# A change to a kernel

A Trainium2 kernel in raw Bass. Each change is traced through the code before it is run; then its result is given, and at the end why.

## The inputs

From the reference program:

~~~python
kernel_name = 'mk_audio_tower_d1_tok_aud1d768_r4_af593a'
~~~

The reference program's inputs, by name, type and shape:

~~~text
x: float32 [4, 120000]
L0_tok_cw0: float32 [128, 1, 10]
L0_tok_cb0: float32 [128]
L0_tok_gw0: float32 [128]
L0_tok_gb0: float32 [128]
L0_tok_cw1: float32 [128, 128, 3]
L0_tok_cb1: float32 [128]
L0_tok_gw1: float32 [128]
L0_tok_gb1: float32 [128]
L0_tok_cw2: float32 [128, 128, 3]
L0_tok_cb2: float32 [128]
L0_tok_gw2: float32 [128]
L0_tok_gb2: float32 [128]
L0_tok_cw3: float32 [128, 128, 3]
L0_tok_cb3: float32 [128]
L0_tok_gw3: float32 [128]
L0_tok_gb3: float32 [128]
L0_tok_cw4: float32 [128, 128, 3]
L0_tok_cb4: float32 [128]
L0_tok_gw4: float32 [128]
L0_tok_gb4: float32 [128]
L0_tok_cw5: float32 [128, 128, 2]
L0_tok_cb5: float32 [128]
L0_tok_gw5: float32 [128]
L0_tok_gb5: float32 [128]
L0_tok_pw: float32 [192, 128]
L0_tok_pb: float32 [192]
L0_attn_W_Q: float32 [12, 192, 64]
L0_attn_b_Q: float32 [12, 64]
L0_attn_W_K: float32 [12, 192, 64]
L0_attn_b_K: float32 [12, 64]
L0_attn_W_V: float32 [12, 192, 64]
L0_attn_b_V: float32 [12, 64]
L0_attn_W_O: float32 [12, 64, 192]
L0_attn_b_O: float32 [192]
L0_ffn_gate_w: float32 [192, 8]
L0_ffn_gate_b: float32 [8]
L0_ffn_w1: float32 [8, 192, 768]
L0_ffn_b1: float32 [8, 768]
L0_ffn_w2: float32 [8, 768, 192]
L0_ffn_b2: float32 [8, 192]
~~~

## The kernel

This version passes the check below. Parts that the changes do not touch are left out, as marked.

~~~python
from contextlib import ExitStack
import numpy as np
import concourse.bass as bass
from concourse import mybir
BATCH, SAMPLES = 4, 120000
COLS, PITCH = 125, 126
ROWS = [192, 96, 48, 24, 12, 6]
CONV_LAYERS, CH, GROUP = 6, 128, 4
TAPS0, STRIDE0 = 10, 5
PER_COL = SAMPLES // COLS
SUB, NBLK = 6, 32
WIN = STRIDE0 * (SUB - 1) + TAPS0
WSCALE = 64.0
BLK_STEP = SUB * STRIDE0
D, HEADS, DH, EXPERTS, FF = 192, 12, 64, 8, 768
D1 = D - 128
PAIRS = HEADS // 2
TOK = ROWS[5] * COLS
SEQ = TOK - 1
TT = -(-TOK // 128)
LASTM = TOK - 128 * (TT - 1)
TILES = BATCH * TT
SLOT_TILES = (BATCH * SEQ + EXPERTS * 127) // 128
ROW = 2 * D + 1
NO_TOKEN = 1 << 20
EPS = 1e-5
SCALE = DH ** -0.5
MASKED = -1.0e5
ACT_ENGINE, DVE_ENGINE, EXP = "act", "dve", "exp"
P_SCALE = 1024.0
def tile_rows(i):
    return LASTM if i == TT - 1 else 128
def tower_jobs():
    jobs = []
# ... lines 35 to 48 left out
            cut = (3, 3) if layer == 5 else (2, 2) if r == 0 else (4, 4) if ROWS[layer] - r > 8 else (4,)
            jobs.append(("conv", (layer, r, cut), (ACT_ENGINE,)))
            r += sum(cut)
        jobs.append(("group", (layer,), (DVE_ENGINE,)))
    jobs += [("embed", (0,), (DVE_ENGINE,)), ("embed", (1,), (DVE_ENGINE,))]
    jobs += [("xtr", (0,), (DVE_ENGINE,)), ("xtr", (1,), (ACT_ENGINE,)), ("xtr", (2,), (DVE_ENGINE,))]
    jobs += [("q", (), (ACT_ENGINE,)), ("k", (), (ACT_ENGINE,))]
    jobs += [("s", (k,), (EXP,)) for k in range(2)]
    return jobs + value_jobs()
def value_jobs():
    return [("v", (half,), (ACT_ENGINE, DVE_ENGINE)) for half in range(2)]
PROBS = 3
TILE_ORDER = (1, 5, 2, 4, 3, 0)
Z_COLS = ((0, 512), (512, TOK))
STEPS = 2 * TT
def pair_jobs(last):
    both = (ACT_ENGINE, DVE_ENGINE)
    jobs = []
    for k in range(STEPS):
        ahead = k + 2
        if ahead < STEPS:
            jobs.append(("s", (ahead,), (EXP,)))
        elif ahead == STEPS + 1 and not last:
            jobs.append(("s", (STEPS,), (EXP,)))
        if k in (TT - 1, TT) and not last:
            jobs.append(("q" if k == TT - 1 else "k", (), (ACT_ENGINE,)))
        if k % TT == TT - 2:
            jobs.append(("z", (k // TT, 1), both))
        if k == TT:
            jobs.append(("z", (0, 0), both))
        jobs.append(("pt", (k,), both))
    if not last:
        jobs.append(("s", (STEPS + 1,), (EXP,)))
    jobs.append(("z", (1, 0), both))
    return jobs if last else jobs + value_jobs()
def samples_jobs():
    return [("xt", (0,), (DVE_ENGINE,)), ("xt", (1,), (DVE_ENGINE,)), ("gram", (), (DVE_ENGINE,)),
            ("taps", (), (DVE_ENGINE,)), ("chan", (), (DVE_ENGINE,)), ("group", (0,), (DVE_ENGINE,))]
def post_jobs():
    jobs = [("wo", (0,), (DVE_ENGINE,)), ("wo", (1,), (DVE_ENGINE,))]
    xt0, xt1, gram, taps, chan, group = samples_jobs()
    jobs += [xt0, xt1, gram, ("tr", (0,), (DVE_ENGINE,)), ("tr", (1,), (ACT_ENGINE,)), taps,
             chan, ("gate", (), (DVE_ENGINE,)), group]
    return jobs
def setup_jobs():
    jobs = [("cwt", (l,), (DVE_ENGINE,)) for l in range(1, CONV_LAYERS)]
    jobs += [("cw0t", (), (ACT_ENGINE,)), ("pwt", (), (ACT_ENGINE,))] + samples_jobs()
    jobs.append(("bias", (), (DVE_ENGINE,)))
    return jobs + [("pad", (), (ACT_ENGINE,))] * (-len(jobs) % 4)
SETUP, TOWER, PAIR, LAST_PAIR, POST, MOE = range(6)
JOBS = {SETUP: setup_jobs(), TOWER: tower_jobs(), PAIR: pair_jobs(False), LAST_PAIR: pair_jobs(True),
        POST: post_jobs()}
def ring_length(phase):
    return len(JOBS[phase])
# ... lines 103 to 105 left out
PHASES = (SETUP, TOWER, PAIR, LAST_PAIR, POST)
RING0 = {SETUP: 0, TOWER: 0, PAIR: ring_length(TOWER), LAST_PAIR: ring_length(TOWER),
         POST: ring_length(TOWER) + ring_length(LAST_PAIR)}
def slot_of(phase, n):
    return RING0[phase] + n
def readers(phase, engine):
    return sum(engine in job[2] for job in JOBS[phase])
NORM_CHUNKS = {1: [5, 4] + [8] * 10 + [7], 2: [5, 4] + [8] * 4 + [7], 3: [5, 4, 8, 7], 4: [6, 6], 5: [6]}
SPLITS = [(0, d) for d in range(24)] + [(l, c) for l in range(1, 5) for c in range(len(NORM_CHUNKS[l]))]
STAGES = 4
COUNTS = {
# ... lines 117 to 147 left out
def split_unit_of(layer, row):
    if layer == 0:
        return (0, 3 * (row // 24) + 2)
    return (layer, next(c for c in range(len(NORM_CHUNKS[layer])) if row < sum(NORM_CHUNKS[layer][:c + 1])))
def at(sem, phase, k, b=None, pr=None):
    setup, *each = COUNTS[sem]
    tower, pair, last_pair, post = each
    before_last = tower + (PAIRS - 1) * pair
    if phase == SETUP:
        return k
    period = before_last + last_pair + post
    if phase == MOE:
        return setup + BATCH * period + k
    base = b * period + setup
    if phase == PAIR:
        return base + pr * pair + (tower + k) if pair else base + (tower + k)
    return base + ({TOWER: 0, LAST_PAIR: before_last, POST: before_last + last_pair}[phase] + k)
def act_order(phase):
    order, held = [], []
    for n, (kind, args, who) in enumerate(JOBS[phase]):
        if EXP in who and phase != TOWER:
            held.append(n)
        elif ACT_ENGINE in who or EXP in who:
            order.append(n)
            if kind == "pt":
                order += held
                held = []
    return order + held
ACT_ORDER = {f: act_order(f) for f in PHASES}
def freed(phase, engine, n):
    if engine == ACT_ENGINE:
        order = ACT_ORDER[phase]
        n = max((m for m in order if m <= n), key=order.index)
        return sum(ACT_ENGINE in JOBS[phase][m][2] for m in order[:order.index(n) + 1])
    return sum(engine in job[2] for job in JOBS[phase][:n + 1])
def norm_chunk_of(layer, row):
    before = sum(len(NORM_CHUNKS[i]) for i in range(1, layer))
    edge = 0
    for n, rows in enumerate(NORM_CHUNKS[layer]):
        edge += rows
        if row < edge:
            return before + n + 1
def job_index(phase, kind, args):
    return next(n for n, job in enumerate(JOBS[phase]) if job[0] == kind and job[1] == args)
def exp_done(phase, k):
    return k + 1 if phase == TOWER else k - 1
def transposed_before(phase, k):
    if k < 0:
        return job_index(PAIR, "pt", (k + STEPS,)) + 1 - len(JOBS[PAIR])
    return job_index(phase, "pt", (k,)) + 1
def audio_tower(nc, ins, out):
    fp32, fp16, bf16, i32 = mybir.dt.float32, mybir.dt.float16, mybir.dt.bfloat16, mybir.dt.int32
    ALU, ACT, AX = mybir.AluOpType, mybir.ActivationFunctionType, mybir.AxisListType
    h1_dram = nc.dram_tensor("h1_scratch", (TILES, 128, D), fp32, kind="Internal").ap()
    x2_dram = nc.dram_tensor("x2_scratch", (TILES, 128, D), fp32, kind="Internal").ap()
    slot_dram = nc.dram_tensor("slot_scratch", (SLOT_TILES * 128, ROW), fp32, kind="Internal").ap()
    ctx = ExitStack()
    with ctx:
        def sb(name, shape, dt=fp32):
            return ctx.enter_context(nc.sbuf_tensor(name, shape, dt))
        def sem(name):
            return ctx.enter_context(nc.semaphore(name))
# ... lines 210 to 254 left out
        rinv = sb("rinv", [128, STEPS])
# ... lines 256 to 263 left out
        STAGE = 8 * PITCH
        ARENA = H0 + Y1 + STAGES * STAGE
        arena = sb("arena", [128, ARENA])
        stage = arena[:, H0 + Y1:ARENA].rearrange("p (s n) -> p s n", s=STAGES)
        def rows_at(first, layer):
            return arena[:, first:first + (ROWS[layer] + 1) * PITCH]
# ... lines 270 to 277 left out
        def take(n):
            a = arena[:, cursor[0]:cursor[0] + n]
            cursor[0] += n
            return a
# ... lines 282 to 299 left out
        probt = take(TT * TOK).bitcast(fp16).rearrange("p (a c t) -> p a c t", a=2, c=TT)
# ... lines 301 to 314 left out
        before = take(128)
# ... lines 316 to 345 left out
        ps = ctx.enter_context(nc.psum_tensor("ps", [128, 8 * 512], fp32))
        def slot(n):
            return ps[:, (n % 4) * 1024:(n % 4 + 1) * 1024]
        def bank(n, i):
            return ps[:, (n % 4) * 1024 + 512 * i:(n % 4) * 1024 + 512 * i + 512]
        S = {name: sem(name) for name in COUNTS}
# ... lines 352 to 372 left out
        N_CONSTS = 15
        N_MOE_CONSTS = 12
        block = ctx.enter_context(nc.Block())
        def wait(eng, name, phase, k, b=None, pr=None):
            assert at(name, phase, k, 0, 0) > 0, (name, phase, k)
            eng.wait_ge(S[name], at(name, phase, k, b, pr))
        def first_layer_rows(a, piece):
            j, i = piece // 3, piece % 3
            rows = a[:, 24 * j * PITCH:24 * (j + 1) * PITCH].rearrange("p (k m c) -> p m k c", m=SUB, c=PITCH)
            return rows[:, 2 * i:2 * i + 2, :, :]
        def split_views(layer, piece):
            if layer == 0:
                src = stage[:, piece % STAGES, :].rearrange("p (m k c) -> p m k c", m=2, c=PITCH)
                return src, first_layer_rows(hs[0][0], piece), first_layer_rows(hs[0][1], piece)
            r = sum(NORM_CHUNKS[layer][:piece])
            cut = slice(r * PITCH, (r + NORM_CHUNKS[layer][piece]) * PITCH)
            return ys[layer][:, cut], hs[layer][0][:, cut], hs[layer][1][:, cut]
# ... lines 390 to 392 left out
            def load(dst, src, loaded=params_loaded):
                sp.dma_start(dst, src, allow_slow_non_contiguous=True).then_inc(loaded, 16)
                n_dmas[loaded] += 1
            def col(a):
                return a.rearrange("(p a) -> p a", a=1)
# ... lines 398 to 415 left out
            def load_pair(pr):
                for n, name in enumerate("QKV"):
                    w = ins[f"L0_attn_W_{name}"].rearrange("(a h) d m -> a d h m", h=2)
                    for buf, rows in ((wqkv0, (0, 128)), (wqkv1[0:D1], (128, D)), (wqkv1[D1:128], (128, D))):
                        if isinstance(pr, int):
                            src = w[pr, rows[0]:rows[1], :, :]
                        else:
                            src = w[bass.ds(pr, 1), rows[0]:rows[1], :, :].rearrange("a d h m -> (a d) h m")
                        sp.dma_start(buf[:, n, :].rearrange("p (h m) -> p h m", h=2), src
                                     ).then_inc(S["w_loaded"], 16)
            def stack_heads(phase, b, pr=None):
                wait(sp, "parts_ready", phase, 1, b, pr)
                for hh in range(2):
                    if hh == 1 and phase == PAIR:
                        wait(sp, "ps_full", phase, job_index(phase, "s", (STEPS - 1,)) + 1, b, pr)
                    rows = slice(DH * hh, DH * hh + DH)
                    for part in range(2):
                        half = slice(DH * part, DH * part + DH)
                        sp.dma_start(q_stack[half, hh, :], q_parts[rows, part, :]
                                     ).then_inc(S[f"head{hh}_stacked"], 16)
                        sp.dma_start(k_stack[half, hh, :, :], k_parts[rows, :, :]
                                     ).then_inc(S[f"head{hh}_stacked"], 16)
# ... lines 438 to 445 left out
            def store_tokens(b):
                wait(sp, "h1_ready", POST, 1, b)
                for src, dst in ((h, h1_dram), (xn, x2_dram)):
                    full = dst[bass.ds(b * TT, TT - 1), :, :].rearrange("t p d -> p t d")
                    sp.dma_start(full, src[:, 0:TT - 1, :]).then_inc(S["scratch_stored"], 16)
                    last = dst[bass.ds(b * TT + TT - 1, 1), 0:LASTM, :].rearrange("t p d -> p t d")
                    sp.dma_start(last, src[0:LASTM, TT - 1:TT, :]).then_inc(S["scratch_stored"], 16)
# ... lines 453 to 466 left out
            def load_experts(some):
                for e in some:
                    sp.dma_start(w1b[0:D1, e, :], ins["L0_ffn_w1"][e, 128:D, :]).then_inc(experts_loaded, 16)
                    sp.dma_start(w2[:, e, :, :], ins["L0_ffn_w2"][e, :, :].rearrange("(c p) d -> p c d", p=128)
                                 ).then_inc(experts_loaded, 16)
# ... lines 472 to 497 left out
            def load_x(i, par, first=False):
                j = i * 2 + par
                if not first:
                    sp.wait_ge(xt_full, j - 1)
                sp.dma_start(xtile[par], slot_dram[bass.ds(j * 128, 128), 0:D]).then_inc(xtile_loaded[par], 16)
            def load_rest(i, par, first=False):
                j = i * 2 + par
                if not first:
                    sp.wait_ge(out_scattered[par], i * 16)
                    sp.wait_ge(scatter_begun[par], i)
                sp.dma_start(rest[par], slot_dram[bass.ds(j * 128, 128), D:ROW]).then_inc(rest_loaded[par], 16)
# ... lines 509 to 527 left out
        def _(pool):
            steps = [0]
            def const(ins_, wait_last=True):
                steps[0] += 1
                ins_.then_inc(consts_ready, 1)
                if wait_last:
                    pool.wait_ge(consts_ready, steps[0])
# ... lines 535 to 554 left out
            def load_samples(b):
                x = ins["x"][b:b + 1, :] if isinstance(b, int) else ins["x"][bass.ds(b, 1), :]
                rows = x.rearrange("a (p n) -> (a p) n", n=PER_COL)
                pool.dma_start(xa[0:COLS, 0:PER_COL], rows).then_inc(S["x_loaded"], 16)
                pool.dma_start(xa[0:COLS - 1, PER_COL:PER_COL + STRIDE0], rows[1:COLS, 0:STRIDE0]
                               ).then_inc(S["x_loaded"], 16)
            def split_weights(phase, b=None, pr=None):
                wait(pool, "w_loaded", phase, 144 if phase == SETUP else 0, b, pr)
                if phase != SETUP:
                    wait(pool, "ps_full", phase, job_index(phase, "v", (1,)) + 1, b, pr)
                times = wscale_col[:, :].unsqueeze(2).to_broadcast([128, 3, 128])
                g.tensor_tensor(w0_parts[:, 0, :, :], wqkv0[:, :, :], times, ALU.mult)
                g.tensor_tensor(w1_high[:, :, :], wqkv1[:, :, :], times, ALU.mult)
                g.tensor_tensor(wqkv0[:, :, :], wqkv0[:, :, :], times, ALU.mult)
                g.tensor_tensor(wqkv1[:, :, :], wqkv1[:, :, :], times, ALU.mult).then_inc(S["w_step"], 1)
                wait(pool, "w_step", phase, 1, b, pr)
                g.tensor_tensor(w0_parts[:, 1, :, :], wqkv0[:, :, :], w0_parts[:, 0, :, :], ALU.subtract)
                g.tensor_tensor(w1_low[0:D1, :, :], wqkv1[0:D1, :, :], w1_high[0:D1, :, :], ALU.subtract
                                ).then_inc(S["w_split"], 1)
            def group_rstd(phase, k, b=None):
                wait(pool, "var_ready", phase, k, b)
                g.tensor_tensor(tmp[:, 2:3], tmp[:, 1:2], neg_half[:, 0:1], ALU.pow).then_inc(S["rstd_ready"], 1)
            def split_next(b, pr):
                wait(pool, "head1_stacked", PAIR, 0, b, pr)
                once = ones_col[:, :].to_broadcast([128, TOK])
                for kind, full, parts in (("q", q_full, q_parts), ("k", k_full, k_parts)):
                    wait(pool, "act_freed", PAIR, freed(PAIR, ACT_ENGINE, job_index(PAIR, kind, ())), b, pr)
                    g.tensor_tensor(parts[:, 0, :], full, once, ALU.mult).then_inc(S[f"{kind}_high"], 1)
                    wait(pool, f"{kind}_high", PAIR, 1, b, pr)
                    last = g.tensor_tensor(parts[:, 1, :], full, parts[:, 0, :], ALU.subtract)
                last.then_inc(S["parts_ready"], 1)
# ... lines 586 to 589 left out
            with pool.Fori(0, BATCH) as b:
                wait(pool, "x_split", TOWER, 0, b)
                wait(pool, "ps_full", TOWER, 0, b)
                load_samples((b + 1) & (BATCH - 1))
                for n in range(1, CONV_LAYERS):
# ... lines 595 to 604 left out
                group_rstd(POST, 2, b)
            wait(pool, "ps_full", MOE, 0)
            wait(pool, "scratch_stored", MOE, 0)
            pool.wait_ge(slots_cleared, 16)
            steps[0] = 0
            def moe_const(ins_):
                steps[0] += 1
                ins_.then_inc(moe_consts, 1)
                pool.wait_ge(moe_consts, steps[0])
# ... lines 614 to 638 left out
            def scatter_out(i, par):
                j = i * 2 + par
                pool.wait_ge(rest_loaded[par], i * 16 + 16)
                pool.wait_ge(y_taken, j + 1)
                g.tensor_tensor(carry[:, par:par + 1], ones_col[:, :], ones_col[:, :], ALU.mult
                                ).then_inc(scatter_begun[par], 1)
                pool.indirect_dma_start(out=out.rearrange("b s d -> (b s) d"),
                                        out_offset=bass.IndirectOffsetOnAxis(
                                            ap=rest[par][:, D:D + 1].bitcast(mybir.dt.uint32), axis=0),
                                        in_=out_tile[par], in_offset=None, bounds_check=BATCH * SEQ - 1,
                                        oob_is_err=False).then_inc(out_scattered[par], 16)
            with pool.Fori(0, SLOT_TILES // 2) as i:
                scatter_out(i, 0)
                scatter_out(i, 1)
            scatter_out(SLOT_TILES // 2, 0)
        @block.scalar
        def _(act):
            a = nc.scalar
            def jobs_of(phase):
                for n in ACT_ORDER[phase]:
                    kind, args, who = JOBS[phase][n]
                    yield slot_of(phase, n), n, kind, args
            for g, n, kind, args in jobs_of(SETUP):
                wait(act, "ps_full", SETUP, n + 1)
                if kind == "cw0t":
                    src = bank(g, 0).bitcast(fp16)[0:3 * WIN, 0:SUB * CH].rearrange("p (m c) -> p m c", m=SUB)
                    a.activation(cw0f[:, :], bank(g, 1)[0:TAPS0, 0:CH], ACT.Copy)
                    a.activation(cw0t[:, :, :], src, ACT.Copy).then_inc(S["act_freed"], 1)
                elif kind == "pwt":
                    a.activation(pwt[:, :], bank(g, 0)[:, 0:D], ACT.Copy).then_inc(S["act_freed"], 1)
                else:
                    a.activation(spare[:, n + 10:n + 11], bank(g, 0)[:, 0:1], ACT.Copy).then_inc(S["act_freed"], 1)
            def normalise(layer, b):
                wait(act, "affine_ready", TOWER, layer, b)
                r = 0
                for rows in NORM_CHUNKS[layer]:
                    src = ys[layer][:, r * PITCH:(r + rows) * PITCH]
                    dst = src
                    if layer == 5:
                        src = src.rearrange("p (r c) -> p r c", c=PITCH)[:, :, 0:COLS]
                        dst = h5t.rearrange("p (c r) -> p r c", r=rows)
                    a.activation(dst, src, ACT.Gelu_apprx_tanh, bias=affine[:, 1:2], scale=affine[:, 0:1]
                                 ).then_inc(S["norm_done"], 1)
                    r += rows
            def attention_job(phase, g, n, kind, args, b, pr=None):
                if kind == "s":
                    (k,) = args
                    i, k_ = TILE_ORDER[k % TT], k % STEPS
                    m = tile_rows(i)
                    if phase != TOWER:
                        wait(act, "ps_full", phase, transposed_before(phase, k - PROBS), b, pr)
                    wait(act, "smax_done", phase, exp_done(phase, k), b, pr)
                    a.activation(prob[k % PROBS][0:m, 0:128 * i + m], slot(g)[0:m, 0:128 * i + m], ACT.Exp,
                                 bias=nmax[0:m, k_:k_ + 1], accum_out=rsum[0:m, k_:k_ + 1]
                                 ).then_inc(S["exp_done"], 1)
                    return
                wait(act, "ps_full", phase, n + 1, b, pr)
                if kind in ("q", "k"):
                    if phase == PAIR:
                        wait(act, "parts_ready", phase, 0, b, pr)
                    dst, w = (q_parts, 0) if kind == "q" else (k_parts, 1)
                    src = slot(g).rearrange("p (k n) -> p k n", k=2)[:, :, 0:TOK // 2]
                    bias = bqkv[:, w, 0:1] if phase == TOWER else bqkv[:, w, bass.ds(pr + 1, 1)]
                    full = q_full if kind == "q" else k_full
                    unscale = (SCALE if kind == "q" else 1.0) / WSCALE
                    if phase == TOWER:
                        a.activation(dst[:, 0, :].rearrange("p (k n) -> p k n", k=2), src, ACT.Identity, bias=bias,
                                     scale=unscale)
                    a.activation(full.rearrange("p (k n) -> p k n", k=2), src, ACT.Identity, bias=bias,
                                 scale=unscale).then_inc(S["act_freed"], 1)
                elif kind == "v":
                    (half,) = args
                    src = slot(g)[:, 0:384].rearrange("p (t h c) -> p t h c", t=3, h=2)
                    a.activation(v_parts[:, 3 * half:3 * half + 3, :, 0:DH], src, ACT.Copy, scale=1.0 / WSCALE
                                 ).then_inc(S["act_freed"], 1)
                elif kind == "pt":
                    (k,) = args
                    i = TILE_ORDER[k % TT]
                    m = tile_rows(i)
                    src = slot(g).rearrange("p (t c) -> p t c", c=128)
                    a.activation(probt[:, 0, 0:i + 1, 128 * i:128 * i + m], src[:, 0:i + 1, 0:m], ACT.Copy
                                 ).then_inc(S["act_freed"], 1)
                else:
                    assert kind == "z"
                    hh, half = args
                    lo, hi = Z_COLS[half]
                    before = freed(phase, DVE_ENGINE, job_index(phase, "z", (0, half))) if hh else 0
                    wait(act, "dve_freed", phase, before, b, pr)
                    a.activation(z_low[0:DH, lo:hi], slot(g)[DH:128, 0:hi - lo], ACT.Copy, scale=1.0 / P_SCALE
                                 ).then_inc(S["act_freed"], 1)
            act.wait_ge(params_loaded, 16 * n_dmas[params_loaded])
            act.wait_ge(q_bias_scaled, 1)
            with act.Fori(0, BATCH) as b:
                layer = 0
                for g, n, kind, args in jobs_of(TOWER):
                    if kind == "conv":
                        if args[0] > 1 and args[1] == 0:
                            normalise(args[0] - 1, b)
                        layer, r, cut = args
                        wait(act, "ps_full", TOWER, n + 1, b)
                        rows = cut[0]
                        dst = ys[layer][:, r * PITCH:(r + sum(cut)) * PITCH]
                        src = slot(g).rearrange("p (k n) -> p k n", k=2)[:, 0:len(cut), 0:rows * PITCH]
                        a.activation(dst.rearrange("p (k n) -> p k n", k=len(cut)), src, ACT.Identity,
                                     scale=1.0 / WSCALE).then_inc(S["act_freed"], 1)
                    elif kind == "conv0":
                        j, i = args
                        if args == (0, 0):
                            wait(act, "affine_ready", TOWER, 0, b)
                            wait(act, "scratch_stored", TOWER, 0, b)
                        wait(act, "ps_full", TOWER, n + 1, b)
                        piece = 3 * j + i
                        if piece >= STAGES:
                            had_it = (0, piece - STAGES)
                            wait(act, "hi_done", TOWER, SPLITS.index(had_it) + 1, b)
                            wait(act, "lo_done", TOWER, SPLITS.index(had_it) + 1, b)
                        src = slot(g).rearrange("p (m n) -> p m n", m=2)[:, :, 0:4 * PITCH]
                        a.activation(stage[:, piece % STAGES, :].rearrange("p (m n) -> p m n", m=2), src,
                                     ACT.Gelu_apprx_tanh,
                                     bias=affine[:, 1:2], scale=affine[:, 0:1]).then_inc(S["act_freed"], 1)
                    elif kind in ("q", "k", "v", "s"):
                        attention_job(TOWER, g, n, kind, args, b)
                    else:
                        assert kind == "xtr"
                        if layer == 5:
                            normalise(5, b)
                            layer = None
                        wait(act, "ps_full", TOWER, n + 1, b)
                        a.activation(xt_parts[:, args[0], :], bank(g, 0).bitcast(fp16)[:, 0:TOK], ACT.Copy
                                     ).then_inc(S["act_freed"], 1)
                with act.Fori(0, PAIRS - 1) as pr:
                    for g, n, kind, args in jobs_of(PAIR):
# ... lines 771 to 773 left out
                for g, n, kind, args in jobs_of(POST):
                    wait(act, "ps_full", POST, n + 1, b)
                    a.activation(xnt1[0:D1, 0:TOK], slot(g)[0:D1, 0:TOK], ACT.Copy).then_inc(S["act_freed"], 1)
            def take_hidden(j, par):
                act.wait_ge(hid_full, j + 1)
                src = slot(1 + par).rearrange("p (k n) -> p k n", k=2)[:, :, 0:FF // 2]
                a.activation(hid[par].rearrange("p (k n) -> p k n", k=2), src, ACT.Gelu).then_inc(hid_taken, 1)
            def take_hidt_end(j, par):
                act.wait_ge(hidt_full, j + 1)
                a.activation(hidt[par][:, 4:6, :], bank(1 + par, 1)[:, 0:256].rearrange("p (c t) -> p c t", c=2),
                             ACT.Copy).then_inc(hidt_taken_act, 1)
            with act.Fori(0, SLOT_TILES // 2) as i:
                take_hidden(i * 2, 0)
# ... lines 787 to 792 left out
        def _(dve):
            v = nc.vector
            state = {"phase": SETUP, "n": 0, "b": None, "pr": None}
            def enter(phase, b=None, pr=None):
                state.update(phase=phase, n=0, b=b, pr=pr)
            def step(ins_):
                state["n"] += 1
                ins_.then_inc(S["dve_step"], 1)
                dve.wait_ge(S["dve_step"], at("dve_step", state["phase"], state["n"], state["b"], state["pr"]))
            def carry_wait():
                v.memset(spare[:, 3:4], 0.0)
            def leave():
                index = PHASES.index(state["phase"])
                assert state["n"] == COUNTS["dve_step"][index], (index, state["n"])
# ... lines 807 to 828 left out
            for n, (kind, args, who) in enumerate(JOBS[SETUP]):
                if kind != "cwt":
                    continue
                wait(dve, "ps_full", SETUP, n + 1)
                (l,) = args
                taps = 2 if l == 5 else 3
                src = bank(n, 0)[:, 0:taps * CH].rearrange("p (k c) -> p k c", k=taps)
                step(v.tensor_scalar(cwt[l][:, 0, :, :], src, WSCALE, None, ALU.mult))
                v.scalar_tensor_tensor(out=cwt[l][:, 1, :, :], in0=src, scalar=WSCALE, in1=cwt[l][:, 0, :, :],
                                       op0=ALU.mult, op1=ALU.subtract).then_inc(S["dve_freed"], 1)
            def group_stats(layer, pieces, b):
                step(last_bn[0])
                carry_wait()
                step(v.bn_aggr(mv[:, :], bn[:, 0:pieces, :].rearrange("p n s -> p (n s)")))
                step(v.tensor_tensor(ms[:, 0:1], mv[:, 0:1], channel_par[:, 0, layer:layer + 1], ALU.add))
                v.scalar_tensor_tensor(out=ms[:, 1:2], in0=ms[:, 0:1], scalar=ms[:, 0:1], in1=mv[:, 1:2],
                                       op0=ALU.mult, op1=ALU.add).then_inc(S["channel_stats"], 1)
            def group_affine(phase, layer, g, n, b=None):
                wait(dve, "ps_full", phase, n + 1, b)
                ins_ = v.tensor_copy(gm[:, :], bank(g, 0)[:, 0:2])
                ins_.then_inc(S["dve_freed"], 1)
                dve.wait_ge(S["dve_freed"], at("dve_freed", phase, freed(phase, DVE_ENGINE, n), b))
                step(v.scalar_tensor_tensor(out=tmp[:, 0:1], in0=gm[:, 0:1], scalar=gm[:, 0:1], in1=gm[:, 1:2],
                                            op0=ALU.mult, op1=ALU.subtract))
# ... lines 853 to 863 left out
            def token_stats(tiles):
                for i in tiles:
                    m = tile_rows(i)
                    last = v.bn_stats(bn[0:m, i, :], h[0:m, i, :])
                return last
# ... lines 869 to 892 left out
            def take_token_rows(g, part, in1, last_inc=True):
                if part == 0:
                    for k in range(2):
                        last = v.tensor_tensor(h[:, 2 * k:2 * k + 2, :],
                                               bank(g, k)[:, 0:2 * D].rearrange("p (t d) -> p t d", t=2),
                                               in1(2 * k, 2, 128), ALU.add)
                else:
                    v.tensor_tensor(h[:, 4, :], bank(g, 0)[:, 0:D], in1(4, 1, 128), ALU.add)
                    last = v.tensor_tensor(h[0:LASTM, 5, :], bank(g, 0)[0:LASTM, D:2 * D], in1(5, 1, LASTM),
                                           ALU.add)
                last.then_inc(S["dve_freed"], 1)
            def halo(layer, b):
                r = ROWS[layer] * PITCH
                high, low = hs[layer]
                v.tensor_copy(high[:, r:r + PITCH], high[:, 1:1 + PITCH])
                v.tensor_copy(low[:, r:r + PITCH], low[:, 1:1 + PITCH]).then_inc(S["halo_done"], 1)
            def split(unit, b):
                src, high, low = split_views(*unit)
                n = SPLITS.index(unit) + 1
                v.tensor_copy(high, src).then_inc(S["hi_done"], 1)
                dve.wait_ge(S["hi_done"], at("hi_done", TOWER, n, b))
                v.tensor_tensor(low, src, high, ALU.subtract).then_inc(S["lo_done"], 1)
            def wait_split(unit, b):
                wait(dve, "hi_done", TOWER, SPLITS.index(unit) + 1, b)
                wait(dve, "lo_done", TOWER, SPLITS.index(unit) + 1, b)
            def normalise_rows(phase, k, b, pr=None):
                i = TILE_ORDER[k % TT]
                m = tile_rows(i)
                wait(dve, "exp_done", phase, exp_done(phase, k), b, pr)
                v.reciprocal(rinv[0:m, k:k + 1], rsum[0:m, k:k + 1]).then_inc(S["rinv_ready"], 1)
                wait(dve, "rinv_ready", phase, k + 1, b, pr)
                rows = prob[k % PROBS][0:m, 0:128 * i + m]
                v.tensor_scalar(rows, rows, rinv[0:m, k:k + 1], P_SCALE, ALU.mult, ALU.mult).then_inc(S["p_ready"], 1)
            def pair_of_heads(phase, b, pr=None):
                normalise_rows(phase, 0, b, pr)
                for n, (kind, args, who) in enumerate(JOBS[phase]):
                    if kind == "s" and 2 <= args[0] < STEPS:
                        normalise_rows(phase, args[0] - 1, b, pr)
                    if kind == "pt" and args[0] == STEPS - 2:
                        normalise_rows(phase, STEPS - 1, b, pr)
                    if DVE_ENGINE in who or kind == "s":
                        attention_job(phase, n, kind, args, b, pr)
            def attention_job(phase, n, kind, args, b, pr=None):
                g = slot_of(phase, n)
                wait(dve, "ps_full", phase, n + 1, b, pr)
                if kind in ("q", "k"):
                    wait(dve, "act_freed", phase, freed(phase, ACT_ENGINE, n), b, pr)
                    full, dst = (q_full, q_parts) if kind == "q" else (k_full, k_parts)
                    last = v.tensor_tensor(dst[:, 1, :], full, dst[:, 0, :], ALU.subtract)
                    if kind == "k":
                        last.then_inc(S["parts_ready"], 1)
                elif kind == "s":
                    (k,) = args
                    i, k_ = TILE_ORDER[k % TT], k % STEPS
                    m = tile_rows(i)
                    v.reduce_max(nmax[0:m, k_:k_ + 1], slot(g)[0:m, 0:128 * i + m], AX.X, negate=True
                                 ).then_inc(S["smax_done"], 1)
                elif kind == "v":
                    (half,) = args
                    wait(dve, "act_freed", phase, freed(phase, ACT_ENGINE, n), b, pr)
                    src = slot(g)[:, 0:384].rearrange("p (t h c) -> p t h c", t=3, h=2)
                    mine = v_parts[:, 3 * half:3 * half + 3, :, :]
                    v.scalar_tensor_tensor(out=mine[:, :, :, DH:128], in0=src, scalar=1.0 / WSCALE,
                                           in1=mine[:, :, :, 0:DH], op0=ALU.mult, op1=ALU.subtract
                                           ).then_inc(S["dve_freed"], 1)
                elif kind == "pt":
                    (k,) = args
                    i = TILE_ORDER[k % TT]
                    m = tile_rows(i)
                    wait(dve, "act_freed", phase, freed(phase, ACT_ENGINE, n), b, pr)
                    src = slot(g).rearrange("p (t c) -> p t c", c=128)
                    mine = probt[:, :, 0:i + 1, 128 * i:128 * i + m]
                    v.tensor_tensor(mine[:, 1, :, :], src[:, 0:i + 1, 0:m], mine[:, 0, :, :], ALU.subtract
                                    ).then_inc(S["dve_freed"], 1)
                else:
                    assert kind == "z"
                    hh, half = args
                    lo, hi = Z_COLS[half]
                    wait(dve, "act_freed", phase, freed(phase, ACT_ENGINE, n), b, pr)
                    rows = zt[DH * hh:DH * hh + DH, :, lo:hi]
                    dst = rows[:, PAIRS - 1, :] if pr is None else rows[:, bass.ds(pr, 1), :].rearrange("p a t -> p (a t)")
                    v.scalar_tensor_tensor(out=dst, in0=slot(g)[0:DH, 0:hi - lo], scalar=1.0 / P_SCALE,
                                           in1=z_low[0:DH, lo:hi], op0=ALU.mult, op1=ALU.add
                                           ).then_inc(S["dve_freed"], 1)
            last_bn = [None]
            def split_samples(phase, b=None):
                wait(dve, "x_loaded", phase, 32 if phase == SETUP else 0, b)
                main = xa[:, 0:PER_COL].rearrange("p (n k) -> p n k", k=BLK_STEP)
                tail = xa[:, BLK_STEP:BLK_STEP + PER_COL].rearrange("p (n k) -> p n k", k=BLK_STEP)[:, :, 0:WIN - BLK_STEP]
                v.tensor_copy(xstack[:, :, 0:BLK_STEP], main)
                step(v.tensor_copy(xstack[:, :, BLK_STEP:WIN], tail))
                v.tensor_tensor(xstack[:, :, WIN:WIN + BLK_STEP], main, xstack[:, :, 0:BLK_STEP], ALU.subtract)
                v.tensor_tensor(xstack[:, :, WIN + BLK_STEP:2 * WIN], tail, xstack[:, :, BLK_STEP:WIN], ALU.subtract)
                v.tensor_copy(xstack[:, :, 2 * WIN:3 * WIN], xstack[:, :, 0:WIN]).then_inc(S["x_split"], 1)
            def samples_job(phase, n, b=None):
                kind, args, _ = JOBS[phase][n]
                g = slot_of(phase, n)
                if kind == "xt":
                    (i,) = args
                    wait(dve, "ps_full", phase, n + 1, b)
                    half = NBLK // 2
                    src = slot(g).bitcast(fp16)[0:3 * WIN, :].rearrange("p (k n) -> p k n", k=2)[:, :, 0:8 * PITCH]
                    dst = xt[:, half * i:half * i + half, :].rearrange("p (k n) c -> p k (n c)", k=2)
                    v.tensor_copy(dst, src).then_inc(S["dve_freed"], 1)
                elif kind in ("gram", "taps"):
                    wait(dve, "ps_full", phase, n + 1, b)
                    dst, m = (gram, WIN) if kind == "gram" else (tap_sums, TAPS0)
                    v.tensor_copy(dst[:, 0:m], bank(g, 0)[0:m, 0:m])
                    v.tensor_copy(dst[:, m:m + 1], bank(g, 1)[0:m, 0:1]).then_inc(S["dve_freed"], 1)
                elif kind == "chan":
                    wait(dve, "ps_full", phase, n + 1, b)
                    count = float(COLS * ROWS[0] - 1)
                    bias = channel_par[:, 0, 0:1]
                    v.tensor_scalar(ms[:, 0:1], bank(g, 0)[:, TAPS0:TAPS0 + 1], 1.0 / count, bias, ALU.mult,
                                    ALU.add)
                    v.tensor_tensor(quad[:, :], bank(g, 0)[:, 0:TAPS0], cw0n[:, :], ALU.mult
                                    ).then_inc(S["dve_freed"], 1)
                    dve.wait_ge(S["dve_freed"], at("dve_freed", phase, freed(phase, DVE_ENGINE, n), b))
                    step(v.reduce_sum(mv[:, 0:1], quad[:, :], AX.X))
                    step(v.scalar_tensor_tensor(out=tmp[:, 0:1], in0=ms[:, 0:1], scalar=2.0, in1=bias,
# ... lines 1013 to 1021 left out
            dve.wait_ge(params_loaded, 16 * n_dmas[params_loaded])
            v.tensor_scalar(bqkv[:, 0, :], bqkv[:, 0, :], SCALE, None, ALU.mult).then_inc(q_bias_scaled, 1)
            for p in range(PAIRS):
                last = v.tensor_copy(v_bias[:, p, :], bqkv[:, 2, p:p + 1].to_broadcast([128, 128]))
            last.then_inc(v_bias_spread, 1)
            for n, (kind, args, who) in enumerate(JOBS[SETUP]):
                if kind in ("xt", "gram", "taps", "chan", "group"):
                    samples_job(SETUP, n)
                elif kind == "bias":
                    wait(dve, "ps_full", SETUP, n + 1)
                    v.tensor_tensor(bo_b[:, :], bo_b[:, :], bank(n, 0)[:, 0:D], ALU.add).then_inc(S["dve_freed"], 1)
            leave()
            with dve.Fori(0, BATCH) as b:
                enter(TOWER, b)
                pieces = 0
                for n, (kind, args, who) in enumerate(JOBS[TOWER]):
                    g = n
                    if kind == "conv0":
                        wait(dve, "act_freed", TOWER, freed(TOWER, ACT_ENGINE, n), b)
                        split((0, 3 * args[0] + args[1]), b)
                    elif kind == "group":
# ... lines 1043 to 1055 left out
                    elif kind == "conv":
                        layer, r, cut = args
                        if layer == 1 and r == 0:
                            wait_split((0, 0), b)
                            halo(0, b)
                        wait(dve, "act_freed", TOWER, freed(TOWER, ACT_ENGINE, n), b)
                        rows = ys[layer].rearrange("p (r c) -> p r c", c=PITCH)
                        for c in cut:
# ... lines 1064 to 1071 left out
                    elif kind == "embed":
                        wait(dve, "ps_full", TOWER, n + 1, b)
                        take_token_rows(g, args[0], lambda i, k, m: pb_b[0:m, :] if k == 1 else
                                        pb_b[:, :].unsqueeze(1).to_broadcast([128, 2, D]))
                        dve.wait_ge(S["dve_freed"], at("dve_freed", TOWER, freed(TOWER, DVE_ENGINE, n), b))
                        if args[0] == 0:
                            token_stats(range(4))
# ... lines 1079 to 1118 left out
                        v.tensor_copy(xnt0[:, 0:TOK], slot(g)[:, 0:TOK]).then_inc(S["dve_freed"], 1)
# ... lines 1120 to 1138 left out
                        v.tensor_copy(spare[:, 4 + n:5 + n], bank(g, 0)[:, 0:1]).then_inc(S["dve_freed"], 1)
                leave()
            total = [0]
            def chain(ins_):
                total[0] += 1
                ins_.then_inc(S["dve_step"], 1)
                dve.wait_ge(S["dve_step"], at("dve_step", MOE, total[0]))
# ... lines 1146 to 1171 left out
            def take_xt(j, par):
                dve.wait_ge(xt_full, j + 1)
                v.tensor_copy(xe0[par], bank(0, par)[:, 0:128])
                v.tensor_copy(xe1[par][0:D1, :], bank(0, par)[0:D1, 128:256]).then_inc(xt_taken, 1)
            def take_hidt(j, par):
                dve.wait_ge(hidt_full, j + 1)
                v.tensor_copy(hidt[par][:, 0:4, :], bank(1 + par, 0).rearrange("p (c t) -> p c t", c=4)
                              ).then_inc(hidt_taken_dve, 1)
            def take_y(i, par, first=False):
                j = i * 2 + par
                dve.wait_ge(y_full, j + 1)
                dve.wait_ge(rest_loaded[par], i * 16 + 16)
                if not first:
                    dve.wait_ge(out_scattered[par], i * 16)
                v.tensor_tensor(out_tile[par], bank(3, par)[:, 0:D], rest[par][:, 0:D], ALU.add
                                ).then_inc(y_taken, 1)
            def two_tiles(i, first=False, last=False):
                j = i * 2
                take_hidt(j, 0)
                take_xt(j + 2, 0)
                if not last:
                    take_xt(j + 3, 1)
                take_hidt(j + 1, 1)
                take_y(i, 0, first)
                take_y(i, 1, first)
# ... lines 1197 to 1225 left out
            def carry_wait(g):
                t.transpose(bank(g, 0)[:, 384:512], ident[:, :], ident[:, :])
# ... lines 1228 to 1230 left out
                def before(n):
                    kinds = ["xt", "gram", "taps", "chan", "group"]
                    return job_index(phase, kinds[kinds.index(kind) - 1], ())
# ... lines 1234 to 1303 left out
            def token_transposes(g, part):
                for i in range(TT):
                    m = tile_rows(i)
                    if part == 0:
                        last = t.transpose(slot(g)[:, 128 * i:128 * i + m], xn[0:m, i, 0:128], ident[0:m, 0:m])
                    else:
                        last = t.transpose(slot(g)[0:D1, 128 * i:128 * i + m], xn[0:m, i, 128:D], ident[0:m, 0:m])
                return last
            def projection_terms(w, cols):
                x_high, x_low, x_rest = (xt_parts[:, a, cols] for a in range(3))
                return [(w0_parts[:, 0, w, :], x_high), (w0_parts[:, 0, w, :], x_low),
                        (w0_parts[:, 1, w, :], x_high), (w1_high[:, w, :], x_rest),
                        (w1_low[:, w, :], x_rest)]
# ... lines 1317 to 1490 left out
            def make_xt(i, par):
                pe.wait_ge(xtile_loaded[par], i * 16 + 16)
                t.transpose(bank(0, par)[:, 0:128], xtile[par][:, 0:128], ident[:, :])
                t.transpose(bank(0, par)[0:D1, 128:256], xtile[par][:, 128:D], ident[:, :]).then_inc(xt_full, 1)
# ... lines 1495 to 1507 left out
            def make_hidt(j, par):
                pe.wait_ge(hid_taken, j + 1)
                for c in range(FF // 128):
                    last = t.transpose(slot(1 + par)[:, 128 * c:128 * c + 128], hid[par][:, 128 * c:128 * c + 128],
                                       ident[:, :])
                last.then_inc(hidt_full, 1)
            def make_y(e, j, par, first=False):
                pe.wait_ge(hidt_taken_dve, j + 1)
                pe.wait_ge(hidt_taken_act, j + 1)
                if not first:
                    pe.wait_ge(y_taken, j - 1)
                dst = bank(3, par)[:, 0:D]
                for c in range(FF // 128):
                    w = w2[:, bass.ds(e, 1), c, :].rearrange("p a d -> p (a d)")
                    t.matmul(dst, hidt[par][:, c, :], w, start=c == 0, stop=False)
                t.matmul(dst, ones[0:1, :], b2[0:1, bass.ds(e, 1), :].rearrange("p a d -> p (a d)"), start=False,
                         stop=True).then_inc(y_full, 1)
            def expert_of(j):
                return pe.value_load(tile_expert[0:1, bass.ds(j, 1)] if not isinstance(j, int)
                                     else tile_expert[0:1, j:j + 1], min_val=0, max_val=EXPERTS - 1)
            def two_tiles(i, first=False, last=False):
                j = i * 2
                experts = [expert_of(j), expert_of(j + 1)]
                make_hidden(experts[0], j, 0, first)
                make_hidden(experts[1], j + 1, 1, first)
                make_hidt(j, 0)
                make_xt(i + 1, 0)
                if not last:
                    make_xt(i + 1, 1)
                make_hidt(j + 1, 1)
                make_y(experts[0], j, 0, first)
                make_y(experts[1], j + 1, 1, first)
# ... lines 1540 to 1552 left out
_INS = (["x"] + [f"L0_tok_{p}{l}" for l in range(CONV_LAYERS) for p in ("cw", "cb", "gw", "gb")]
        + ["L0_tok_pw", "L0_tok_pb"] + [f"L0_attn_{p}_{q}" for q in "QKVO" for p in ("W", "b")]
        + ["L0_ffn_gate_w", "L0_ffn_gate_b", "L0_ffn_w1", "L0_ffn_b1", "L0_ffn_w2", "L0_ffn_b2"])
def kernel(**inputs):
# ... lines 1557 to 1559 left out
    arrays, args = {}, {}
    for name in _INS:
        a = np.ascontiguousarray(inputs[name])
        arrays[f"in_{name}"] = a
        args[name] = nc.dram_tensor(f"in_{name}", a.shape, mybir.dt.from_np(a.dtype), kind="ExternalInput").ap()
    out = nc.dram_tensor("out", (BATCH, SEQ, D), mybir.dt.float32, kind="ExternalOutput").ap()
# ... lines 1566 to 1569 left out
~~~

## The check

Each version is built for the chip and then run in the instruction-level simulator with its race detector on. The run must end, and the outputs must be finite and agree with the reference within bounds. A version can fail by a data race, a semaphore race, a deadlock, NaN or inf, wrong values, a read of memory that it has not written, or a refusal by the build. The simulator fills memory that was never written with NaN and refuses most reads of bytes that still belong to an earlier tile. The race detector takes semaphore waits and drains, with what follows from them, as order. Queue order serves between TensorE's matmuls and transposes, except in the row-tile case below; on another engine it does not order a compute instruction's write after an earlier compute instruction's read, whatever the distance. It also counts as data races, when nothing orders them, two engines on one PSUM bank and 32-partition quadrant, reads included; two matmuls from different row tiles of one tiling mode into one bank and quadrant; and two Pool instructions in which different Q7 cores both read or both write the same 16 partitions, the cores being counted from each operand's start partition. A wait on an engine's compute instruction covers its earlier compute instructions. Most reads of SBUF or PSUM bytes last written under another tensor's name are refused, padding included.

## Change 1, to the kernel above

~~~diff
--- before.py
+++ after.py
@@ -58,7 +58,7 @@
 def value_jobs():
     return [("v", (half,), (ACT_ENGINE, DVE_ENGINE)) for half in range(2)]
 PROBS = 3
-TILE_ORDER = (1, 5, 2, 4, 3, 0)
+TILE_ORDER = (5, 1, 4, 2, 3, 0)
 Z_COLS = ((0, 512), (512, TOK))
 STEPS = 2 * TT
 def pair_jobs(last):
@@ -72,15 +72,15 @@
             jobs.append(("s", (STEPS,), (EXP,)))
         if k in (TT - 1, TT) and not last:
             jobs.append(("q" if k == TT - 1 else "k", (), (ACT_ENGINE,)))
-        if k % TT == TT - 2:
+        jobs.append(("pt", (k,), both))
+        if k % TT == TT - 3:
             jobs.append(("z", (k // TT, 1), both))
         if k == TT:
             jobs.append(("z", (0, 0), both))
-        jobs.append(("pt", (k,), both))
     if not last:
         jobs.append(("s", (STEPS + 1,), (EXP,)))
-    jobs.append(("z", (1, 0), both))
-    return jobs if last else jobs + value_jobs()
+        jobs += value_jobs()
+    return jobs + [("z", (1, 0), both)]
 def samples_jobs():
     return [("xt", (0,), (DVE_ENGINE,)), ("xt", (1,), (DVE_ENGINE,)), ("gram", (), (DVE_ENGINE,)),
             ("taps", (), (DVE_ENGINE,)), ("chan", (), (DVE_ENGINE,)), ("group", (0,), (DVE_ENGINE,))]
@@ -162,23 +162,30 @@
     if phase == PAIR:
         return base + pr * pair + (tower + k) if pair else base + (tower + k)
     return base + ({TOWER: 0, LAST_PAIR: before_last, POST: before_last + last_pair}[phase] + k)
-def act_order(phase):
-    order, held = [], []
+def engine_order(phase, engine):
+    order, scores, sums = [], [], []
     for n, (kind, args, who) in enumerate(JOBS[phase]):
-        if EXP in who and phase != TOWER:
-            held.append(n)
-        elif ACT_ENGINE in who or EXP in who:
+        if phase not in (PAIR, LAST_PAIR):
+            if engine in who or EXP in who:
+                order.append(n)
+        elif kind == "s" and engine == ACT_ENGINE:
+            scores.append(n)
+        elif kind == "z":
+            sums.append(n)
+        elif engine in who or EXP in who:
+            if kind == "v":
+                order += scores
+                scores = []
             order.append(n)
             if kind == "pt":
-                order += held
-                held = []
-    return order + held
-ACT_ORDER = {f: act_order(f) for f in PHASES}
+                order += sums + scores
+                scores, sums = [], []
+    return order + scores + sums
+ORDER = {(f, engine): engine_order(f, engine) for f in PHASES for engine in (ACT_ENGINE, DVE_ENGINE)}
 def freed(phase, engine, n):
-    if engine == ACT_ENGINE:
-        order = ACT_ORDER[phase]
-        n = max((m for m in order if m <= n), key=order.index)
-        return sum(ACT_ENGINE in JOBS[phase][m][2] for m in order[:order.index(n) + 1])
+    if engine != EXP and phase in (PAIR, LAST_PAIR):
+        order = ORDER[phase, engine]
+        return sum(engine in JOBS[phase][m][2] for m in order[:order.index(n) + 1])
     return sum(engine in job[2] for job in JOBS[phase][:n + 1])
 def norm_chunk_of(layer, row):
     before = sum(len(NORM_CHUNKS[i]) for i in range(1, layer))
@@ -655,7 +662,7 @@
         def _(act):
             a = nc.scalar
             def jobs_of(phase):
-                for n in ACT_ORDER[phase]:
+                for n in ORDER[phase, ACT_ENGINE]:
                     kind, args, who = JOBS[phase][n]
                     yield slot_of(phase, n), n, kind, args
             for g, n, kind, args in jobs_of(SETUP):
@@ -708,6 +715,8 @@
                                  scale=unscale).then_inc(S["act_freed"], 1)
                 elif kind == "v":
                     (half,) = args
+                    if phase == PAIR:
+                        wait(act, "ps_full", phase, job_index(phase, "z", (1, 0)) + 1, b, pr)
                     src = slot(g)[:, 0:384].rearrange("p (t h c) -> p t h c", t=3, h=2)
                     a.activation(v_parts[:, 3 * half:3 * half + 3, :, 0:DH], src, ACT.Copy, scale=1.0 / WSCALE
                                  ).then_inc(S["act_freed"], 1)
@@ -716,8 +725,8 @@
                     i = TILE_ORDER[k % TT]
                     m = tile_rows(i)
                     src = slot(g).rearrange("p (t c) -> p t c", c=128)
-                    a.activation(probt[:, 0, 0:i + 1, 128 * i:128 * i + m], src[:, 0:i + 1, 0:m], ACT.Copy
-                                 ).then_inc(S["act_freed"], 1)
+                    a.activation(probt[:, 0, 0:i + 1, 128 * i:128 * i + m], src[:, 0:i + 1, 0:m], ACT.Copy,
+                                 scale=P_SCALE).then_inc(S["act_freed"], 1)
                 else:
                     assert kind == "z"
                     hh, half = args
@@ -922,16 +931,16 @@
                 v.reciprocal(rinv[0:m, k:k + 1], rsum[0:m, k:k + 1]).then_inc(S["rinv_ready"], 1)
                 wait(dve, "rinv_ready", phase, k + 1, b, pr)
                 rows = prob[k % PROBS][0:m, 0:128 * i + m]
-                v.tensor_scalar(rows, rows, rinv[0:m, k:k + 1], P_SCALE, ALU.mult, ALU.mult).then_inc(S["p_ready"], 1)
+                v.tensor_scalar(rows, rows, rinv[0:m, k:k + 1], None, ALU.mult).then_inc(S["p_ready"], 1)
             def pair_of_heads(phase, b, pr=None):
                 normalise_rows(phase, 0, b, pr)
-                for n, (kind, args, who) in enumerate(JOBS[phase]):
+                for n in ORDER[phase, DVE_ENGINE]:
+                    kind, args, who = JOBS[phase][n]
                     if kind == "s" and 2 <= args[0] < STEPS:
                         normalise_rows(phase, args[0] - 1, b, pr)
                     if kind == "pt" and args[0] == STEPS - 2:
                         normalise_rows(phase, STEPS - 1, b, pr)
-                    if DVE_ENGINE in who or kind == "s":
-                        attention_job(phase, n, kind, args, b, pr)
+                    attention_job(phase, n, kind, args, b, pr)
             def attention_job(phase, n, kind, args, b, pr=None):
                 g = slot_of(phase, n)
                 wait(dve, "ps_full", phase, n + 1, b, pr)
@@ -962,8 +971,9 @@
                     wait(dve, "act_freed", phase, freed(phase, ACT_ENGINE, n), b, pr)
                     src = slot(g).rearrange("p (t c) -> p t c", c=128)
                     mine = probt[:, :, 0:i + 1, 128 * i:128 * i + m]
-                    v.tensor_tensor(mine[:, 1, :, :], src[:, 0:i + 1, 0:m], mine[:, 0, :, :], ALU.subtract
-                                    ).then_inc(S["dve_freed"], 1)
+                    v.scalar_tensor_tensor(out=mine[:, 1, :, :], in0=src[:, 0:i + 1, 0:m], scalar=P_SCALE,
+                                           in1=mine[:, 0, :, :], op0=ALU.mult, op1=ALU.subtract
+                                           ).then_inc(S["dve_freed"], 1)
                 else:
                     assert kind == "z"
                     hh, half = args
~~~

### Trace

1. Hunks in order.
 - `TILE_ORDER` becomes (5,1,4,2,3,0): tile per step, `prob` widths, `probt` columns.
 - `pair_jobs`: each `z` follows its step's `pt`, half 1 at `k % TT == TT - 3`; `z (1,0)` goes after the `v` jobs. Touches PSUM slots and `ps_full` numbers.
 - `engine_order`, `ORDER` and `freed`: drain order on ACT and DVE, and `act_freed`/`dve_freed` counts.
 - `jobs_of` uses `ORDER`.
 - ACT `v` gains a `ps_full` wait.
 - ACT `pt` gains `scale=P_SCALE`; `normalise_rows` drops it; DVE `pt` becomes `scalar_tensor_tensor`.
 - `pair_of_heads` walks `ORDER[phase, DVE_ENGINE]`.

2. The PAIR list, with TT=6 and STEPS=12: 0 s2, 1 pt0, 2 s3, 3 pt1, 4 s4, 5 pt2, 6 s5, 7 pt3, 8 z01, 9 s6, 10 pt4, 11 s7, 12 q, 13 pt5, 14 s8, 15 k, 16 pt6, 17 z00, 18 s9, 19 pt7, 20 s10, 21 pt8, 22 s11, 23 pt9, 24 z11, 25 pt10, 26 s12, 27 pt11, 28 s13, 29 v0, 30 v1, 31 z10. That is 32 jobs, the same multiset as before, so counts built from `JOBS` and the ring phase keep their totals. LAST_PAIR has 26, also unchanged.

3. Drain orders. ACT: 1,0,3,2,5,4,7,6,10,8,9,12,13,11,15,16,14,19,17,18,21,20,23,22,25,24,27,26,28,29,30,31. DVE: 0..7,9,10,8,11,13,14,16,18,19,17,20,21,22,23,25,24,26,27,28,29,30,31. Every job with the engine in `who` appears once.

4. Does postponing a `z` past the next `pt` starve a slot? z01 is job 8, slot 0; the next user is job 12, and z01 is drained after job 10. z00 (17) is drained after 19, before 21 needs slot 1. z11 (24) is drained after 25, before 28. In LAST_PAIR: 8 after 10, 15 after 17, 22 after 23, 25 at the end. The intervening `pt` is always less than four jobs later, so no slot cycle closes.

5. Do the softmax chains cycle? DVE at job 9 runs `normalise_rows(5)`, which waits for exp 5 (job 6), drained by ACT after 7; DVE has done 7. At job 20 it needs exp 9 (job 18); ACT order there is 19,17,18, and DVE has already done 19 and 17. At job 25 it needs exp 11 (job 22), drained by ACT after 23; DVE has done 23. ACT at 24 waits for DVE's z01, much earlier. No cycle in the visible waits.

6. Are `prob` buffers reused safely? Exp k writes `prob[k % 3]` after `transposed_before(phase, k - PROBS)`. For k=2 that is 27+1-32 = -4, the previous pair's pt11. For s12 it is pt9 (job 23), for s13 pt10 (25). The waits are found by `job_index`, so they follow the new list.

7. Does each `z` have its tiles? `Z_COLS` half 1 is columns 512..750, tiles 4 and 5, at steps 2 and 0; z01 follows pt3. Half 0 is tiles 0 to 3, at steps 5,1,3,4; z00 follows pt6, z10 follows pt11. PE's own `z` waits are in left-out lines.
 Overwrite: pt6 writes tile 5, columns 640..749, while z00 reads 0..511, and z01 (8) precedes pt6 (16). pt7 writes tile 1, columns 128..255, after `ps_full` 20, which includes z00 at 17. Next pair's pt1 waits past z10. The byte ranges are disjoint or ordered.

8. `v_parts` is the riskiest move, since v0 and v1 now precede z10, which reads the old heads' values. Added: `wait(act, "ps_full", phase, job_index(phase, "z", (1, 0)) + 1, b, pr)`, value 32. PE can reach job 31 without the v drains: its slot 3 was job 27, drained earlier by both; jobs 29 and 30 use slots last held by 25 and 26, and exp of 26 precedes v on ACT. DVE's half waits for `act_freed` of the same `v`, hence also after z10. That closes both race and deadlock. In TOWER no z is outstanding.

9. `z_low`: ACT's hh=1 write waits for DVE's hh=0 read by `freed(phase, DVE_ENGINE, ...)`, counted in DVE order; hh=0 waits for count 0, meaning the whole previous phase. DVE reads after `act_freed` of that job in ACT order. Ordered.

10. Can `freed` raise for a job outside an order? `freed(PAIR, DVE_ENGINE, 12)` would, q not being in the DVE order. Visible callers pass q and k with ACT, and z with DVE. `slot_free` is left out; the test `engine != EXP` fits a caller going through `who`, though that is not proved. The phase tail keeps its shared ACT+DVE counts: slots 1,2,3 are still remaining 2,1,0, as for z,v,v before.

11. Arithmetic: `rows` is now P ≤ 1; ACT writes fp16(1024·P), at most 1024; DVE writes 1024·P minus that. z still multiplies by 1/P_SCALE. Immediate scale on Copy is used by `v` already, and `scalar_tensor_tensor` has one PSUM tensor input, which the Trainium skill's PSUM page allows.

12. Stale PSUM under the new scale? For tile 5, m=110, `src[:, 0:i + 1, 0:m]` reads all 128 partitions, but the last key block has just 110 keys. If the unseen transpose covers 110 columns, partitions 110..127 of columns 640..749 keep older data. pt6 at job 16 is in slot 0, last used by q (job 12), which holds 64·q there. Multiplied by 1024 these exceed fp16's 65504 where the raw q exceeds about 1. So inf may be written into padding rows of `probt` block 5.
 Does it reach z? `v_parts` rows 110..127 of that block come from the same kind of padding, and stale values there would already spoil the sum if contracted; so z plausibly contracts 110 rows. The PE lines are left out, so neither the transpose width nor the contraction can be settled. DVE gives finite minus inf, an inf and not NaN. This remains the open risk.

13. Tower scores: s0 is now tile 5, 750 columns in a 1024-column slot, and s1 tile 1. `rsum`, `nmax` and `rinv` use the same m by `TILE_ORDER` everywhere shown.

14. Weighing: the visible schedule shows no race or cycle. The riskiest new access is `v` overwriting `v_parts`, closed by the wait on 32. The leading residual fault is inf in tile 5's padding rows (E), which depends on unseen lines and on whether a padding inf counts. The forecast is a pass.

Verdict before the run: it passes the check (chance of passing: 66 in 100).

### Result

The version produced NaN or inf.

~~~text
NonfiniteError: arena has 303 nonfinite elements, 0.35866477272727276%
~~~

## Trying a fix

Step 12 found this: 303 / 0.35866477% gives 84480 elements, or 128 × 6 × 110, the tile 5 `pt` output inside `arena`. Both drains of block 5 must skip partitions 110..127, where nothing is transposed; moving the scale back would still convert stale PSUM values.

~~~diff
--- before.py
+++ after.py
@@ -31,4 +31,6 @@
 def tile_rows(i):
     return LASTM if i == TT - 1 else 128
+def key_blocks(i):
+    return [(0, i, 128), (i, i + 1, LASTM)] if i == TT - 1 else [(0, i + 1, 128)]
 def tower_jobs():
     jobs = []
@@ -726,6 +728,8 @@
                     m = tile_rows(i)
                     src = slot(g).rearrange("p (t c) -> p t c", c=128)
-                    a.activation(probt[:, 0, 0:i + 1, 128 * i:128 * i + m], src[:, 0:i + 1, 0:m], ACT.Copy,
-                                 scale=P_SCALE).then_inc(S["act_freed"], 1)
+                    for lo, hi, keys in key_blocks(i):
+                        last = a.activation(probt[0:keys, 0, lo:hi, 128 * i:128 * i + m], src[0:keys, lo:hi, 0:m],
+                                            ACT.Copy, scale=P_SCALE)
+                    last.then_inc(S["act_freed"], 1)
                 else:
                     assert kind == "z"
@@ -972,7 +976,9 @@
                     src = slot(g).rearrange("p (t c) -> p t c", c=128)
                     mine = probt[:, :, 0:i + 1, 128 * i:128 * i + m]
-                    v.scalar_tensor_tensor(out=mine[:, 1, :, :], in0=src[:, 0:i + 1, 0:m], scalar=P_SCALE,
-                                           in1=mine[:, 0, :, :], op0=ALU.mult, op1=ALU.subtract
-                                           ).then_inc(S["dve_freed"], 1)
+                    for lo, hi, keys in key_blocks(i):
+                        last = v.scalar_tensor_tensor(out=mine[0:keys, 1, lo:hi, :], in0=src[0:keys, lo:hi, 0:m],
+                                                      scalar=P_SCALE, in1=mine[0:keys, 0, lo:hi, :],
+                                                      op0=ALU.mult, op1=ALU.subtract)
+                    last.then_inc(S["dve_freed"], 1)
                 else:
                     assert kind == "z"
~~~

Both drains now touch only transposed probabilities, at most 1, so 1024 times them fits fp16. Each job still increments once, on its second instruction, which covers the first, so no count moves. The new risk is a left-out `z` matmul that contracts all 128 rows of block 5 and would read stale or unwritten bytes; the padding rows of `v_parts` make 110 rows likely. A scheduling fault behind the first one also remains possible. Chance of passing: 77 in 100.

The patched version passed the check.

The run confirms that leaving the padding out of both drains ends the failure; it did not test either drain alone, or a chip. The patch cures the fault, with the change's schedule and scale kept and a second instruction per engine for tile 5. "nothing is transposed" there was a guess at left-out lines. "must skip" is too strong: finite values would satisfy the check. "on its second instruction" holds for tile 5 alone; other tiles have one.

## Why change 1 failed

The rule comes from the check, which lists NaN or inf as a failure, and here it already failed on values in `arena`. A scale applied by a copy out of PSUM acts on every lane that the copy reads, so the bound on the probabilities does not bound its output. Before the change `normalise_rows` applied P_SCALE to `prob[...][0:m, ...]`, before the transpose, so the padding lanes were copied at 1×. Harm on a chip is unclear, because the rows that `z` contracts are not printed.

The trace in hindsight. Step 12 reached the cause: "inf may be written into padding rows of `probt` block 5." Step 14 called it the leading residual fault, left open "whether a padding inf counts", and still forecast a pass. Whether `z` contracts those rows, which step 12 asked, did not matter to the failing run: the check lists "NaN or inf" as a failure, and the message names `arena`, whose 84480 elements are just what DVE's half of the same `pt` job reads as `in1`. It did matter to the repair, which leaves those rows unwritten by `pt`; the pass fits a `z` that contracts 110 rows but does not prove it.

Step 11 was false as a bound on the instruction. It wrote "at most 1024" for the probabilities only, while the copy reads all 128 partitions.

The printed code makes the overflow plausible, though the message does not name the job. For q, `unscale` is `SCALE / WSCALE`, so PSUM holds 64 times the raw q, before `SCALE` and the bias. Job 12's second half spans columns 512 to 886 of the slot that job 16 uses next, which include 640 to 749. The nonfinite elements would be about 15 in 100 of the 1980 padding elements, a plausible share for a raw q above 1 in magnitude, and step 12 had the threshold right. The job list of step 2 and the drain orders of step 3 recount correctly.

To carry over. When a scale moves from before a transpose to the copy out of PSUM, bound every lane the copy reads, stale padding partitions included, against the output dtype.
